# Attention schedule: new slots for the probability-times-value matmuls and for the filler steps that share the miscellaneous PSUM bank

A Trainium2 kernel in raw Bass, reviewed for correctness before it was run.

## The reference

~~~python
import numpy as np
import jax
import jax.numpy as jnp
def _softmax(x, axis=-1):
    return jax.nn.softmax(x, axis=axis)
def _gelu(x):
    return jax.nn.gelu(x, approximate=True)
def _silu(x):
    return jax.nn.silu(x)
def _sigmoid(x):
    return jax.nn.sigmoid(x)
def _layernorm(x, axis=-1, eps=1e-05):
    m = jnp.mean(x, axis=axis, keepdims=True)
    v = jnp.var(x, axis=axis, keepdims=True)
    return (x - m) / jnp.sqrt(v + eps)
def _scatter_add(tgt, idx, src, axis=0):
    return tgt.at[idx].add(src)
def _segment_sum(src, seg, n):
    return jax.ops.segment_sum(src, seg, n)
kernel_name = 'mk_cond_resid_d4_seqx_r4_2487bc'
def setup_inputs(seed: int=0):
    np.random.seed(seed)
    _w = jnp.asarray
    def _rec_inputs():
        import jax
        import jax.numpy as jnp
        _rk = jax.random.key(seed)
        x = -0.0002928 + 1 * jax.random.normal(jax.random.fold_in(_rk, 1), (8, 512, 256), jnp.float32)
        _lenS = 512 - jax.random.randint(jax.random.fold_in(_rk, 7), (8,), 0, max(1, 512 // 4) + 1, jnp.int32)
        _lenS2 = 512 - jax.random.randint(jax.random.fold_in(_rk, 8), (8,), 0, max(1, 512 // 4) + 1, jnp.int32)
        cond_256 = -0.106481 + 1.03144 * jax.random.normal(jax.random.fold_in(_rk, 12), (8, 64), jnp.float32)
        cond_64 = 0.0223021 + 1.01123 * jax.random.normal(jax.random.fold_in(_rk, 13), (8, 64), jnp.float32)
        _validS = jnp.arange(512)[None, :] < _lenS[:, None]
        _validS2 = jnp.arange(512)[None, :] < _lenS2[:, None]
        _causal = jnp.tril(jnp.ones((512, 512), dtype=bool))
        mask_SxS_bk1 = jnp.broadcast_to(_validS[0:1, :], (512, 512))
        return (x, cond_256, cond_64, mask_SxS_bk1)
    x, cond_256, cond_64, mask_SxS_bk1 = _rec_inputs()
    def _L0_cond_setup():
        import jax, jax.numpy as jnp
        import numpy as np
        EPS = 1e-06
        key = jax.random.key(seed)
        ks = jax.random.split(key, 8)
        B, S, E, C = (2, 512, 256, 64)
        x = jax.random.normal(ks[0], (B, S, E), dtype=jnp.float32)
        mask = jnp.triu(jnp.ones((S, S), dtype=bool), k=1)
        conditioning = jax.random.normal(ks[1], (B, C), dtype=jnp.float32)
        sc = 1.0 / np.sqrt(E)
        Wq = jax.random.normal(ks[2], (E, E), dtype=jnp.float32) * sc
        Wk = jax.random.normal(ks[3], (E, E), dtype=jnp.float32) * sc
        Wv = jax.random.normal(ks[4], (E, E), dtype=jnp.float32) * sc
        Wo = jax.random.normal(ks[5], (E, E), dtype=jnp.float32) * sc
        rms_scale = jnp.ones((E,), dtype=jnp.float32)
        Wc = jax.random.normal(ks[6], (2 * E, C), dtype=jnp.float32) * 0.02
        bc = jax.random.normal(ks[7], (2 * E,), dtype=jnp.float32) * 0.02
        return {'x': x, 'mask': mask, 'conditioning': conditioning, 'Wq': Wq, 'Wk': Wk, 'Wv': Wv, 'Wo': Wo, 'rms_scale': rms_scale, 'Wc': Wc, 'bc': bc}
    _L0_cond_all = _L0_cond_setup()
    _L0_cond_in = {k: v for k, v in _L0_cond_all.items() if k in ('Wq', 'Wk', 'Wv', 'Wo', 'rms_scale', 'Wc', 'bc')}
    del _L0_cond_all
    def _L1_cond_setup():
        import jax, jax.numpy as jnp
        import numpy as np
        TOP_K = 2
        EPS = 1e-06
        B, S, H, G, E, M = (2, 512, 256, 64, 8, 512)
        key = jax.random.key(seed)
        ks = jax.random.split(key, 16)
        s_h = 1.0 / np.sqrt(H)
        s_g = 1.0 / np.sqrt(G)
        s_m = 1.0 / np.sqrt(M)
        return {'x': jax.random.normal(ks[0], (B, S, H), jnp.float32), 'genre_embed': jax.random.normal(ks[1], (B, 1, G), jnp.float32), 'rms_w': jnp.ones((H,), jnp.float32), 'wg_W': jax.random.normal(ks[2], (H, E), jnp.float32) * s_h, 'wg_b': jnp.zeros((E,), jnp.float32), 'gg_W': jax.random.normal(ks[3], (G, E), jnp.float32) * s_g, 'gg_b': jnp.zeros((E,), jnp.float32), 'W1': jax.random.normal(ks[4], (E, H, M), jnp.float32) * s_h, 'b1': jnp.zeros((E, M), jnp.float32), 'W2': jax.random.normal(ks[5], (E, M, M), jnp.float32) * s_m, 'b2': jnp.zeros((E, M), jnp.float32), 'W3': jax.random.normal(ks[6], (E, M, H), jnp.float32) * s_m, 'b3': jnp.zeros((E, H), jnp.float32)}
    _L1_cond_all = _L1_cond_setup()
    _L1_cond_in = {k: v for k, v in _L1_cond_all.items() if k in ('rms_w', 'wg_W', 'wg_b', 'gg_W', 'gg_b', 'W1', 'b1', 'W2', 'b2', 'W3', 'b3')}
    del _L1_cond_all
    def _L2_cond_setup():
        import math
        import jax, jax.numpy as jnp
        import numpy as np
        from jax.scipy.linalg import cholesky, solve_triangular
        B, S, D, O, K, R = (4, 2048, 256, 256, 64, 64)
        def build_dct_basis(dim: int, num_bases: int) -> np.ndarray:
            num_bases = min(num_bases, dim)
            positions = np.arange(dim, dtype=np.float32)[None, :]
            modes = np.arange(num_bases, dtype=np.float32)[:, None]
            basis = np.cos(math.pi / float(dim) * (positions + 0.5) * modes)
            basis[0] = basis[0] / math.sqrt(2.0)
            basis = basis * math.sqrt(2.0 / float(dim))
            return basis.astype(np.float32)
        def _orthogonalize_mode_to_rank(raw: jnp.ndarray) -> jnp.ndarray:
            raw = raw.astype(jnp.float32)
            gram = raw.T @ raw
            eye = jnp.eye(raw.shape[1], dtype=jnp.float32)
            chol = cholesky(gram + 0.0001 * eye, lower=True)
            inv_chol = solve_triangular(chol, eye, lower=True)
            q = raw @ inv_chol.T
            signs = jnp.sign(jnp.sum(q * raw, axis=0, keepdims=True))
            signs = jnp.where(signs == 0, jnp.ones_like(signs), signs)
            return q * signs
        key = jax.random.key(seed)
        k1, k2, k3, k4, k5 = jax.random.split(key, 5)
        x = jax.random.normal(k1, (B, S, D), dtype=jnp.float32)
        spectral_coeff = jax.random.normal(k2, (B, K), dtype=jnp.float32)
        rank_coeff = jax.random.normal(k3, (B, R), dtype=jnp.float32)
        input_basis = jnp.asarray(build_dct_basis(D, K))
        diag = min(K, R)
        mode_to_rank = 0.02 * jax.random.normal(k4, (K, R), dtype=jnp.float32)
        mode_to_rank = mode_to_rank.at[:diag, :diag].add(jnp.eye(diag, dtype=jnp.float32))
        output_basis = 0.02 * jax.random.normal(k5, (R, O), dtype=jnp.float32)
        return {'x': x, 'spectral_coeff': spectral_coeff, 'rank_coeff': rank_coeff, 'input_basis': input_basis, 'mode_to_rank': mode_to_rank, 'output_basis': output_basis}
    _L2_cond_all = _L2_cond_setup()
    _L2_cond_in = {k: v for k, v in _L2_cond_all.items() if k in ('input_basis', 'mode_to_rank', 'output_basis')}
    del _L2_cond_all
    def _L3_cond_setup():
        import jax, jax.numpy as jnp
        import numpy as np
        EPS = 1e-08
        def hamilton(q1, q2):
            w1, x1, y1, z1 = (q1[..., i, :] for i in range(4))
            w2, x2, y2, z2 = (q2[..., i, :] for i in range(4))
            w = w1 * w2 - x1 * x2 - y1 * y2 - z1 * z2
            x = w1 * x2 + x1 * w2 + y1 * z2 - z1 * y2
            y = w1 * y2 - x1 * z2 + y1 * w2 + z1 * x2
            z = w1 * z2 + x1 * y2 - y1 * x2 + z1 * w2
            return jnp.stack([w, x, y, z], axis=-2)
        def _normalize(q):
            return q / jnp.sqrt(jnp.sum(q * q, axis=0, keepdims=True) + EPS)
        key = jax.random.key(seed)
        k1, k2, k3, k4 = jax.random.split(key, 4)
        B, T, d_model = (4, 1024, 256)
        quat_dim = d_model // 4
        x = jax.random.normal(k1, (B, T, d_model), dtype=jnp.float32)
        q_left = jax.random.normal(k2, (4, quat_dim), dtype=jnp.float32)
        q_right = jax.random.normal(k3, (4, quat_dim), dtype=jnp.float32)
        spectral_gate = jax.random.uniform(k4, (1, 1, 1, quat_dim), dtype=jnp.float32)
        return {'x': x, 'q_left': q_left, 'q_right': q_right, 'spectral_gate': spectral_gate}
    _L3_cond_all = _L3_cond_setup()
    _L3_cond_in = {k: v for k, v in _L3_cond_all.items() if k in ('q_right', 'spectral_gate')}
    del _L3_cond_all
    return {'x': x, 'cond_256': cond_256, 'cond_64': cond_64, 'mask_SxS_bk1': mask_SxS_bk1, 'L0_cond_Wq': _L0_cond_in['Wq'], 'L0_cond_Wk': _L0_cond_in['Wk'], 'L0_cond_Wv': _L0_cond_in['Wv'], 'L0_cond_Wo': _L0_cond_in['Wo'], 'L0_cond_rms_scale': _L0_cond_in['rms_scale'], 'L0_cond_Wc': _L0_cond_in['Wc'], 'L0_cond_bc': _L0_cond_in['bc'], 'L1_cond_rms_w': _L1_cond_in['rms_w'], 'L1_cond_wg_W': _L1_cond_in['wg_W'], 'L1_cond_wg_b': _L1_cond_in['wg_b'], 'L1_cond_gg_W': _L1_cond_in['gg_W'], 'L1_cond_gg_b': _L1_cond_in['gg_b'], 'L1_cond_W1': _L1_cond_in['W1'], 'L1_cond_b1': _L1_cond_in['b1'], 'L1_cond_W2': _L1_cond_in['W2'], 'L1_cond_b2': _L1_cond_in['b2'], 'L1_cond_W3': _L1_cond_in['W3'], 'L1_cond_b3': _L1_cond_in['b3'], 'L2_cond_input_basis': _L2_cond_in['input_basis'], 'L2_cond_mode_to_rank': _L2_cond_in['mode_to_rank'], 'L2_cond_output_basis': _L2_cond_in['output_basis'], 'L3_cond_q_right': _L3_cond_in['q_right'], 'L3_cond_spectral_gate': _L3_cond_in['spectral_gate']}
def reference(x, cond_256, cond_64, mask_SxS_bk1, L0_cond_Wq, L0_cond_Wk, L0_cond_Wv, L0_cond_Wo, L0_cond_rms_scale, L0_cond_Wc, L0_cond_bc, L1_cond_rms_w, L1_cond_wg_W, L1_cond_wg_b, L1_cond_gg_W, L1_cond_gg_b, L1_cond_W1, L1_cond_b1, L1_cond_W2, L1_cond_b2, L1_cond_W3, L1_cond_b3, L2_cond_input_basis, L2_cond_mode_to_rank, L2_cond_output_basis, L3_cond_q_right, L3_cond_spectral_gate):
    import jax
    import jax.numpy as jnp
    def _L0_cond_ref(x, mask, conditioning, Wq, Wk, Wv, Wo, rms_scale, Wc, bc):
        import jax, jax.numpy as jnp
        import numpy as np
        EPS = 1e-06
        B, S, E = x.shape
        H = 16
        D = E // H
        scale = D ** (-0.5)
        def proj(W):
            return (x @ W.T).reshape(B, S, H, D).transpose(0, 2, 1, 3)
        q, k, v = (proj(Wq), proj(Wk), proj(Wv))
        scores = jnp.einsum('bhsd,bhtd->bhst', q, k) * scale
        scores = jnp.where(mask[None, None, :, :], -jnp.inf, scores)
        attn = jax.nn.softmax(scores, axis=-1)
        out = jnp.einsum('bhst,bhtd->bhsd', attn, v)
        out = out.transpose(0, 2, 1, 3).reshape(B, S, E)
        out = out @ Wo.T
        rms = jnp.sqrt(jnp.mean(out * out, axis=-1, keepdims=True) + EPS)
        xn = out / rms * rms_scale
        mod = jax.nn.silu(conditioning) @ Wc.T + bc
        shift, sc = jnp.split(mod, 2, axis=-1)
        xn = xn * (1.0 + sc[:, None, :]) + shift[:, None, :]
        return xn
    def _L1_cond_ref(x, genre_embed, rms_w, wg_W, wg_b, gg_W, gg_b, W1, b1, W2, b2, W3, b3):
        import jax, jax.numpy as jnp
        import numpy as np
        TOP_K = 2
        EPS = 1e-06
        E = W1.shape[0]
        var = jnp.mean(x * x, axis=-1, keepdims=True)
        xn = rms_w * (x * jax.lax.rsqrt(var + EPS))
        gate = xn @ wg_W + wg_b + (genre_embed @ gg_W + gg_b)
        gate_w = jax.nn.softmax(gate, axis=-1)
        topk_w, topk_i = jax.lax.top_k(gate_w, TOP_K)
        cw = jnp.sum(jax.nn.one_hot(topk_i, E, dtype=x.dtype) * topk_w[..., None], axis=-2)
        h1 = jax.nn.relu(jnp.einsum('bsh,ehm->bsem', x, W1) + b1)
        h2 = jax.nn.relu(jnp.einsum('bsem,emn->bsen', h1, W2) + b2)
        out_e = jnp.einsum('bsen,enh->bseh', h2, W3) + b3
        return jnp.einsum('bseh,bse->bsh', out_e, cw)
    def _L2_cond_ref(x, spectral_coeff, rank_coeff, input_basis, mode_to_rank, output_basis):
        import math
        import jax, jax.numpy as jnp
        import numpy as np
        from jax.scipy.linalg import cholesky, solve_triangular
        B, S, D, O, K, R = (4, 2048, 256, 256, 64, 64)
        def build_dct_basis(dim: int, num_bases: int) -> np.ndarray:
            num_bases = min(num_bases, dim)
            positions = np.arange(dim, dtype=np.float32)[None, :]
            modes = np.arange(num_bases, dtype=np.float32)[:, None]
            basis = np.cos(math.pi / float(dim) * (positions + 0.5) * modes)
            basis[0] = basis[0] / math.sqrt(2.0)
            basis = basis * math.sqrt(2.0 / float(dim))
            return basis.astype(np.float32)
        def _orthogonalize_mode_to_rank(raw: jnp.ndarray) -> jnp.ndarray:
            raw = raw.astype(jnp.float32)
            gram = raw.T @ raw
            eye = jnp.eye(raw.shape[1], dtype=jnp.float32)
            chol = cholesky(gram + 0.0001 * eye, lower=True)
            inv_chol = solve_triangular(chol, eye, lower=True)
            q = raw @ inv_chol.T
            signs = jnp.sign(jnp.sum(q * raw, axis=0, keepdims=True))
            signs = jnp.where(signs == 0, jnp.ones_like(signs), signs)
            return q * signs
        mtr = _orthogonalize_mode_to_rank(mode_to_rank).astype(x.dtype)
        proj = jnp.einsum('bsd,kd->bsk', x, input_basis.astype(x.dtype))
        proj = proj * spectral_coeff[:, None, :]
        hidden = jnp.einsum('bsk,kr->bsr', proj, mtr)
        hidden = hidden * rank_coeff[:, None, :]
        out = jnp.einsum('bsr,ro->bso', hidden, output_basis.astype(x.dtype))
        return out
    def _L3_cond_ref(x, q_left, q_right, spectral_gate):
        import jax, jax.numpy as jnp
        import numpy as np
        EPS = 1e-08
        def hamilton(q1, q2):
            w1, x1, y1, z1 = (q1[..., i, :] for i in range(4))
            w2, x2, y2, z2 = (q2[..., i, :] for i in range(4))
            w = w1 * w2 - x1 * x2 - y1 * y2 - z1 * z2
            x = w1 * x2 + x1 * w2 + y1 * z2 - z1 * y2
            y = w1 * y2 - x1 * z2 + y1 * w2 + z1 * x2
            z = w1 * z2 + x1 * y2 - y1 * x2 + z1 * w2
            return jnp.stack([w, x, y, z], axis=-2)
        def _normalize(q):
            return q / jnp.sqrt(jnp.sum(q * q, axis=0, keepdims=True) + EPS)
        B, T, d_model = x.shape
        quat_dim = d_model // 4
        x_quat = x.reshape(B, T, 4, quat_dim)
        x_spectral = jnp.fft.fft(x_quat, axis=1)
        x_filtered = jnp.fft.ifft(x_spectral * spectral_gate, axis=1).real.astype(x.dtype)
        q_left_n = _normalize(q_left)
        q_right_n = _normalize(q_right)
        conj_sign = jnp.array([1.0, -1.0, -1.0, -1.0], dtype=x.dtype)[:, None]
        q_right_conj = q_right_n * conj_sign
        x_right = hamilton(x_filtered, q_right_conj)
        x_rotated = hamilton(q_left_n, x_right)
        return x_rotated.reshape(B, T, d_model)
    x = x + _L0_cond_ref(x, mask_SxS_bk1, cond_256, L0_cond_Wq, L0_cond_Wk, L0_cond_Wv, L0_cond_Wo, L0_cond_rms_scale, L0_cond_Wc, L0_cond_bc)
    x = x + _L1_cond_ref(x, cond_256[:, None, :], L1_cond_rms_w, L1_cond_wg_W, L1_cond_wg_b, L1_cond_gg_W, L1_cond_gg_b, L1_cond_W1, L1_cond_b1, L1_cond_W2, L1_cond_b2, L1_cond_W3, L1_cond_b3)
    x = x + _L2_cond_ref(x, cond_256, cond_64, L2_cond_input_basis, L2_cond_mode_to_rank, L2_cond_output_basis)
    x = x + _L3_cond_ref(x, cond_256, L3_cond_q_right, L3_cond_spectral_gate)
    return x
_drawn_inputs = setup_inputs
def setup_inputs(seed=0):
    import zlib
    import numpy as np
    out = dict(_drawn_inputs(seed))
    spreads = {'L0_cond_rms_scale': (1.0, 0.2),
     'L1_cond_rms_w': (1.0, 0.2),
     'L1_cond_wg_b': (0.0, 0.1),
     'L1_cond_gg_b': (0.0, 0.1),
     'L1_cond_b1': (0.0, 0.484),
     'L1_cond_b2': (0.0, 0.337),
     'L1_cond_b3': (0.0, 0.1)}
    factors = {}
    for name, (base, spread) in spreads.items():
        noise = np.random.default_rng([zlib.crc32(name.encode()), seed]).standard_normal(out[name].shape)
        drawn = base * np.exp(spread * noise) if base else spread * noise
        out[name] = jnp.asarray(drawn.astype(out[name].dtype))
    for name, factor in factors.items():
        out[name] = (out[name] * factor).astype(out[name].dtype)
    return out
~~~

## The kernel before

This version passed the check below.

Parts that the change does not touch are left out, as marked.

~~~python
import struct
import numpy as np
from contextlib import ExitStack
import concourse.bass as bass
import concourse.mybir as mybir
F32 = mybir.dt.float32
F32R = mybir.dt.float32r
BF16 = mybir.dt.bfloat16
U8 = mybir.dt.uint8
I32 = mybir.dt.int32
U32 = mybir.dt.uint32
ALU = mybir.AluOpType
ACT = mybir.ActivationFunctionType
AX = mybir.AxisListType
P = 128
B, S, E = 8, 512, 256
H = 16
D = E // H
C = 64
NX = 8
M = 512
KT = E // P
ST = S // P
NT = B * ST
GH = 4
NG = H // GH
GROUPS = B * NG
PARTS = 3
FIRST_SENDS = ((0, 2, 4), (1, 3), (5,)), ((1,), (), (4,))
FIRST_KEY_SENDS = ((0, 0),), ((5, 0), (2, 1), (3, 1))
FIRST_PROJECTS = range(2, 6)
PAIRS = [(0, 0), (1, 0), (0, 1), (1, 1), (0, 2), (2, 0)]
KQ = len(PAIRS) * D
ROW_PAIRS = 4
KR = ROW_PAIRS * D
ROW_HEADS = (0, 2, 1, 3)
ROW_BANKS = (0, 1, 2, 7)
STACK_STEPS = 3
MASKED = -7.0 * 2.0 ** 125
TWO_MINUS_ONES = struct.unpack("<f", struct.pack("<I", 0xBF80BF80))[0]
SEEDED_HEADS = (3,), (0,), (3,), (0,)
SHIFTS = 2
FLOOR = -1.0e38
TW = 256
TT = TW // P
TOPK = 2
NTILES = B * S * TOPK // TW + NX - 1
REGION = B * S + TW
NULL_ROW = NX * REGION
LOST_ROW = NULL_ROW + TW
RW = E + 2
KB = 64
BETA = 3
HT = M // P
CW = 512
NS, NL, NY, ROWS_FIRST = 7, 4, 3, 5
QD = E // 4
W_COLS = ((0, KT * M), (KT * M, (KT + HT) * M), ((KT + HT) * M, (KT + HT) * M + HT * E))
W_ALL = W_COLS[2][1]
B_ALL = 2 * HT + E
CHUNKS = NX * W_ALL // CW
CHUNK_BUFFERS = 3
WARM = 12
MATRIX_PAUSE = 0
ONE_BANK = ("project", "project_v", "modulation", "maxima_rows", "project_o", "turn_x1", "gate", "place")
APART = 2
KNOWN = B - 2
EARLY = (KNOWN * S * TOPK - NX * (TW - 1)) // TW
LATE = NTILES - EARLY
assert EARLY % 2 == 0
HALVES = EARLY // 2, (LATE + 1) // 2
TABLE_PARTS = 5
# ... lines 73 to 86 left out
    def at(self, stage, before=0):
        return self.sem, self.value[stage] - before
class Queue:
    def __init__(self, engine):
        self.engine, self.seen = engine, {}
    def wait_ge(self, sem, value):
        if value > self.seen.get(sem.name, 0):
            self.seen[sem.name] = value
            self.engine.wait_ge(sem, value)
def slot_of(h):
    g, hh = divmod(h, GH)
    return hh // 2 * (H // 2) + g * (GH // 2) + hh % 2
def pair_rows(half, r):
    if r < ROW_PAIRS:
        first, step = half * KR + r, ROW_PAIRS
    else:
        first, step = (KR, KR // 2)[half] + r - ROW_PAIRS, len(PAIRS) - ROW_PAIRS
    return slice(first, first + (D - 1) * step + 1, step)
def shift_rows_of(half):
    return slice(0, SHIFTS) if half else slice(KQ, KQ + SHIFTS)
def bank_free(order):
    cols = 0
    for step in reversed(order):
        if step[0] in ONE_BANK:
            return False
        if step[0] in ("layer1", "layer2", "layer3"):
            return True
        cols += step[0] == "col"
        if cols == APART:
            return True
    return True
def bank_read(order):
    last = next(step[0] for step in reversed(order) if step[0] in ONE_BANK + ("logits", "ranks"))
    return last not in ("gate", "place")
def chain(b, out, attention=False):
    def bank():
        while attention and not bank_free(out.order):
            yield
    apart = 2 if b == B - 1 else 1
    if b == 0:
        out.append(("shift_rows", b))
    for st in range(ST):
        yield
        out.append(("square_o", b, st))
    out.append(("residual", b))
    for _ in range({KNOWN - 1: 11, KNOWN: 16, B - 1: 6}.get(b, 8)):
        yield
    for st in range(ST):
        out.append(("scale", b, st))
        yield
    out.append(("normalised", b))
    for _ in range({KNOWN - 1: 3, B - 1: 10}.get(b, 5)):
        yield
    out.append(("keep", b))
    for k in range(KT):
        yield
        yield from bank()
        out.append(("turn_x1", b, k))
    for st in range(ST):
        out.append(("square_x1", b, st))
        yield
    out.append(("root_x1", b))
    for _ in range(4):
        yield
    yield from bank()
    out.append(("gate", b))
    yield
    out.append(("logits", b))
    for _ in range(7 if b == B - 1 else 2):
        yield
    for step in ("gate_max", "gate_exp", "gate_norm"):
        out.append((step, b))
        for _ in range(1 if step == "gate_exp" else apart):
            yield
    for k in range(TOPK):
        out.append(("pick", b, k))
        for _ in range(apart):
            yield
        out.append(("picked", b, k))
        if k == 0:
            for _ in range(apart):
                yield
    out.append(("count", b))
    if b + 1 < B:
        out.append(("shift_rows", b + 1))
    for _ in range(4 if b == KNOWN - 1 else 6):
        yield
    yield from bank()
    out.append(("place", b))
    yield
    out.append(("ranks", b))
    if b == B - 1:
        out.append(("pads",))
    tables = [("table", int(b == B - 1), part) for part in range(TABLE_PARTS)] if b in (KNOWN - 1, B - 1) else []
    out.append(("slot", b, 0))
    for _ in range(2):
        yield
        out.extend(tables[:1])
        del tables[:1]
    for k in range(TOPK):
        out.append(("index", b, k))
        if k + 1 < TOPK:
            out.append(("slot", b, k + 1))
        else:
            yield
            yield
        out.append(("weight", b, k))
        for st in range(ST):
            out.append(("scatter", b, k, st))
            if st % 2:
                yield
                out.extend(tables[:1])
                del tables[:1]
def matrices(out):
    out.append(("gram",))
    yield
    for j in range(KB - 1):
        out.append(("eliminate", j))
        yield
    for n in range(BETA + 3):
        out.append(("orthogonalise", n))
        yield
    for q in range(2):
        out.append(("norm", q))
        yield
        for n in range(BETA + 1):
            out.append(("root", q, n))
            yield
        out.append(("unit", q))
    out.append(("gate_quat",))
    for i in range(4):
        out.append(("right", i))
        yield
    for i in range(4):
        for k in range(4):
            out.append(("left", i, k))
            if k % 2:
                yield
    for j in range(4):
        out.append(("spread", j))
        yield
    out.append(("basis_copy",))
    for i in range(4):
        out.append(("basis_quat", i))
        yield
    out.append(("basis_done",))
    out.append(("ranked", 0))
    yield
    out.append(("mixed", 0))
    yield
    for b in range(2):
        out.append(("combined", b))
        yield
def attention_order(out):
    def project_steps(b):
        return [("project", b, qk, half) for qk in range(2) for half in range(2)]
    def value_steps(b):
        steps = [("project_v", b, st) for st in range(ST)]
        for n in reversed(range(STACK_STEPS if b else 0)):
            steps.insert(n + 1, ("stack", b, n))
        return steps
    def finish_steps(b):
        return [("project_o", b, st) for st in range(ST)] + [("chain", b)]
    chains, todo, rests, parted = [], [], [], []
    def work_off():
        step = todo.pop(0)
        if step[0] == "chain":
            chains.append(chain(step[1], out, True))
        else:
            out.append(step)
            if step[0] == "project":
                rests.append(("rest",) + step[1:])
        if todo and todo[0][0] in ("stack", "chain"):
            work_off()
    for half in range(2):
        for qk in range(2):
            step = ("project", 0, qk, half)
            if (qk, half) in ((1, 0), (0, 1)):
                out.append(("masks", half))
            out.extend((step, ("rest",) + step[1:]))
            if qk:
                out.append(("send_key", half, 0))
            out.append(("part",) + step[1:])
        out.append(("send_key", half, 1))
        for qk, part in ((0, 0), (0, 1), (1, 0), (0, 2), (1, 2)):
            out.append(("send", qk, half, part))
    out.append(("constants",))
    out.extend(value_steps(0))
    first_rows = [(i, hh, st) for n in range(2) for i in range(2) for st in range(ST) for hh in (2 * n, 2 * n + 1)]
    for i in range(GROUPS + 3):
        b = i // NG
        if i % NG == 0 and b + 1 < B:
            todo[:0] = project_steps(b + 1)
        if i % NG == 2 and b + 1 < B:
            todo += value_steps(b + 1)
        if i == 2:
            todo += [("prepare",), ("modulation",)]
        for k in range(ST):
            if i % NG == 2 and k == 2 and 0 <= b - 1 < B - 1:
                todo += finish_steps(b - 1)
            g, kt = (i - 2, k - 2) if k > 1 else (i - 3, ST - 2 + k)
            if 2 <= i < GROUPS:
                out.append(("rows", i, k))
            for n in range(GH):
                if i < 2:
                    found = first_rows[(i * ST + k) * GH + n]
                    out.extend((("one_row", *found), ("row", *found)))
                elif i < GROUPS:
                    out.append(("row", i, ROW_HEADS[n], k))
                if n == 0 and ((i, k) == (1, 2) or k == 0 and 2 <= i <= GROUPS):
                    out.append(("split_maxima", i - 1))
                if 0 <= i - 2 < GROUPS:
                    out.append(("col", i - 2, k, n))
                    if i == 2 and k % 2 == 0 and n == 2:
                        out.append(("clear", i - 2, k, 0))
                if (i, k, n) == (GROUPS + 2, 0, 2):
                    for m in range(HT):
                        out.append(("layer1", 0, m))
                if n == 1 and k % 2 == 0 and 0 <= g < GROUPS:
                    out.append(("weigh", g, kt))
                    out.append(("weigh", g, kt + 1))
                if i * ST + k in FIRST_PROJECTS and n == 1 and i < 2:
                    work_off()
                if n == (3 if i < 2 else 0) and rests:
                    step = rests.pop(0)
                    out.append(step)
                    parted.append(("part",) + step[1:])
                if n == 2 and parted:
                    out.append(parted.pop(0))
                if 0 <= i - 3 < GROUPS:
                    if (k, n) == (1, 1):
                        out.append(("normalise", i - 3))
                    elif (k, n) == (1, 3):
                        out.append(("divide", i - 3))
                    elif (k, n) == (2, 0) and i % 2 == 0:
                        out.append(("turn_back", i - 3))
                if (i < GROUPS or i < GROUPS + 2 and n % 2) and chains and next(chains[0], chains) is chains:
                    chains.pop(0)
                if n == 1 and k % 2 and i >= 2 and todo and todo[0][0] != "project" and bank_read(out.order):
                    work_off()
                if (i, k, n) == (1, 2, 2) or (k, n) == (0, 3) and 2 <= i <= GROUPS:
                    out.append(("maxima_rows", i - 1))
            n, step = divmod((i - 1) * ST + k, 2)
            for name, c in ((("store_chunk", n - 2), ("split_chunk", n - 1), ("fetch_chunk", n)), ())[step]:
                if 0 <= c < CHUNKS:
                    out.append((name, c))
            if k == 3 and i == GROUPS - NG // 2:
                out.append(("first_weights",))
            if (i, k) == (GROUPS, 1):
                out.append(("near",))
                for j in range(2):
                    out.extend((("fetch_rows", j), ("fetch_biases", j)))
                out.append(("fetch_rows", 2))
                for layer in range(3):
                    out.append(("fetch_weights", layer, 0))
            if (i, k) == (GROUPS + 1, 2):
                out.append(("turn", 0))
            if (i, k) == (GROUPS + 1, 3):
                out.append(("stacks",))
                for layer in range(3):
                    out.append(("fetch_weights", layer, 1))
            if todo and i >= 2 and (k or i > GROUPS) and bank_read(out.order):
                work_off()
    out.extend(todo)
    return chains
def expert_order(out, side, later):
    def fetch(layer, j):
        if j < NTILES:
            out.append(("fetch_weights", layer, j))
    def fetch_rows(j):
        if j < NTILES:
            out.extend((("fetch_rows", j), ("fetch_biases", j)))
    def add_output(j, tt):
        if j >= 0:
            out.append(("add", j, tt))
    def small_step(matrix):
        if next(later, out) is out and matrix:
            next(side, out)
    out.extend((("experts", "transfers"), ("fetch_biases", 2)))
    for j in range(3, ROWS_FIRST):
        fetch_rows(j)
    out.append(("quaternions",))
    fetch(0, 2)
    for j in range(NTILES):
        for m in range(HT):
            out.append(("layer2", j, m))
            small_step(m % 2 == 0)
            if (j, m) == (0, 1):
                out.extend((("experts", "engines"), ("turn", 1)))
        fetch(1, j + 2)
        add_output(j - 1, TT - 1)
        for m in range(HT):
            if j + 1 < NTILES:
                out.append(("layer1", j + 1, m))
            small_step(m == 1)
        fetch(0, j + 3)
        for tt in range(TT):
            out.append(("layer3", j, tt))
            small_step(tt == 0)
        fetch(2, j + 2)
        if j:
            fetch_rows(j - 1 + ROWS_FIRST)
        for tt in range(TT - 1):
            add_output(j, tt)
        if j + 2 < NTILES:
            out.append(("turn", j + 2))
    add_output(NTILES - 1, TT - 1)
    assert next(side, out) is out and next(later, out) is out
    for pair in range(1, B // 2 + 1):
        for step in ("ranked", "mixed"):
            if pair < B // 2:
                out.append((step, pair))
        if pair > 1:
            out.extend((("combined", 2 * pair - 2), ("combined", 2 * pair - 1)))
def final_order(out):
    for b in range(NL):
        out.append(("fetch_x2", b))
    for k in range(KT):
        out.append(("turn_x2", 0, k))
    for b in range(B):
        for k in range(KT if b + 1 < B else 0):
            out.append(("turn_x2", b + 1, k))
        for st in range(ST):
            out.append(("last", b, st))
        if b + NL < B:
            out.append(("fetch_x2", b + NL))
        out.append(("store", b))
def stages(order, name):
    return [tuple(at) for step, *at in order if step == name]
def build(nc, d, out):
    with ExitStack() as ctx:
        _build(nc, ctx, d, out)
def _build(nc, ctx, d, out):
    V, A, G, T = nc.vector, nc.scalar, nc.gpsimd, nc.tensor
    first, second, third = [], [], []
    side = []
    pieces = matrices(side)
    class Writer:
        def __init__(self):
            self.order = first
        def append(self, step):
            self.order.append(step)
        def extend(self, steps):
            self.order.extend(steps)
    writer = Writer()
    def piece_by_piece():
        for _ in range(MATRIX_PAUSE):
            yield
        for _ in pieces:
            writer.extend(side)
            side.clear()
            yield
        writer.extend(side)
        side.clear()
    def later(chains):
        for rest in chains:
            yield from rest
        for st in range(ST):
            writer.append(("project_o", B - 1, st))
            yield
        yield from chain(B - 1, writer)
    chains = attention_order(writer)
    writer.order = second
    expert_order(writer, piece_by_piece(), later(chains))
    final_order(third)
    order = first + second + third
    phase = ExitStack()
    def sb(name, shape, dt=F32):
        return phase.enter_context(nc.sbuf_tensor(name, shape, dt))
    def lasting(name, shape, dt=F32):
        return ctx.enter_context(nc.sbuf_tensor(name, shape, dt))
    bank = [ctx.enter_context(nc.psum_tensor(f"bank{i}", [P, 512], F32)) for i in range(8)]
    ident = lasting("ident", [P, P])
    empty = lasting("empty", [P, TT, RW])
    table = lasting("table", [P, 3 * NTILES], I32)
    mtrT = lasting("mtrT", [P, P])
    cond_cols = lasting("cond_cols", [P, 2, B // 2])
    below = lasting("below", [KB, KB])
    elim = lasting("elim", [P, 2 * KB])
    raw = lasting("raw", [KB, 2, KB])
    pivot = lasting("pivot", [KB, 8])
    with nc.sbuf_tensor("stacks0", [P, 2, H, S], BF16) as stacks0:
        pass
    w0 = lasting("w0", [P, W_ALL // CW, 2, CW], F32R)
    with ExitStack() as before:
        x2T = [before.enter_context(nc.sbuf_tensor(f"x2T{i}", [P, KT, S], F32)) for i in range(2)]
        fin = [before.enter_context(nc.sbuf_tensor(f"fin{i}", [P, ST, E], F32)) for i in range(2)]
        x2b = [before.enter_context(nc.sbuf_tensor(f"x2b{i}", [P, ST, E], F32)) for i in range(NL)]
    upper = lasting("upper", [P, P], BF16)
    ones = lasting("ones", [P, P], BF16)
    xw = lasting("xw", [P, ST, RW])
    rows2 = lasting("rows2", [P, TT, RW])
    biases1 = lasting("biases1", [P, B_ALL])
    x1T = lasting("x1T", [P, KT, S])
    xin = [lasting(f"xin{i}", [P, ST, E]) for i in range(2)]
    osb = lasting("osb", [P, ST, E])
    oT_last = lasting("oT_last", [P, NG // 2, S])
    wo = lasting("wo", [P, NG // 2, E])
    squared = [lasting(f"squared{i}", [P, E], BF16) for i in range(2)]
    gain_shift = [lasting(f"gain_shift{i}", [P, 2 * E]) for i in range(2)]
    gain, shift = ([a[:, n * E:(n + 1) * E] for a in gain_shift] for n in range(2))
    wg = lasting("wg", [P, KT, NX])
    rmsw = lasting("rmsw", [P, KT])
    ggw = lasting("ggw", [C + 2, NX])
    condR = lasting("condR", [C + 2, B])
    ssq = lasting("ssq", [P, 4, ST])
    newton = lasting("newton", [P, 4, ST])
    ints = lasting("ints", [P, 2 * NX + NT + 1 + 2 * sum(HALVES)], I32)
    flts = lasting("flts", [P, 2 * NX + NT + 1 + 2 * sum(HALVES)])
    gt = lasting("gt", [P, 8, ST, NX])
    gs = lasting("gs", [P, 8, ST])
    cnt = lasting("cnt", [P, ST, NX], BF16)
    logits = lasting("logits", [P, ST + 1, NX])
    ranks = lasting("ranks", [P, 2 * ST, NX])
    run = [lasting(f"run{i}", [P, ST + 1, NX]) for i in range(2)]
    idx = [lasting(f"idx{i}", [P, TOPK, ST], U32) for i in range(2)]
    tb = lasting("tb", [P, 8, NX])
    tbi = lasting("tbi", [P, NX], I32)
    ends = lasting("ends", [P, NX], I32)
    tj = lasting("tj", [P, 2, LATE, NX])
    tv = lasting("tv", [P, 5, LATE])
    loaded = lasting("loaded", [P, NTILES + 2])
    wqk = sb("wqk", [P, 2, KT, E])
    wv = sb("wv", [P, KT, E])
    xT = [sb(f"xT{i}", [P, KT, S]) for i in range(2)]
    parts = [sb(f"parts{i}", [P, 2, PARTS, S], BF16) for i in range(2)]
    rest = [sb(f"rest{i}", [P, S]) for i in range(2)]
    identb = sb("identb", [P, P], BF16)
    mneg = sb("mneg", [P, 2, ST, S], BF16)
    qst = [stacks0[:, 0], sb("qst1", [P, H, S], BF16)]
    kst = [stacks0[:, 1], sb("kst1", [P, H, S], BF16)]
    vaug = [sb(f"vaug{i}", [P, ST, H, D + 1]) for i in range(2)]
    junk = [sb(f"junk{i}", [P, S], BF16) for i in range(2)]
    rowmax = [sb(f"rowmax{i}", [P, GH, ST]) for i in range(2)]
    m2 = [sb(f"m2_{i}", [P, ST, P], BF16) for i in range(2)]
    mrow = [sb(f"mrow{i}", [GH * SHIFTS, S], BF16) for i in range(2)]
    pt = [sb(f"pt{i}", [P, S]) for i in range(12)]
    turned = [sb(f"turned{i}", [P, 16, 32]) for i in range(2)]
    rden = [sb(f"rden{i}", [P, 16]) for i in range(2)]
# ... lines 526 to 555 left out
    split_dram = nc.dram_tensor("split_parts", (B, 2, PARTS, H // 8 * P, S), BF16, kind="Internal").ap()
    modulation_dram = nc.dram_tensor("modulations", (B, 2 * E), F32, kind="Internal").ap()
    x2_dram = nc.dram_tensor("x2", (B * S + TW, E), F32, kind="Internal").ap()
    split_weights = nc.dram_tensor("split_weights", (NX, P, W_ALL // CW, 2, CW), U32, kind="Internal").ap()
    routed = nc.dram_tensor("routed", (LOST_ROW + P, RW), F32, kind="Internal").ap()
    def sem(name):
        return ctx.enter_context(nc.semaphore(name))
    def signal(name, events, step=1):
        return Signal(sem(name), events, step)
    def of(name):
        return stages(order, name)
    projects, rows_at, cols_at = of("project"), of("row"), of("col")
    b_st = [(b, st) for b in range(B) for st in range(ST)]
    projected = signal("projected", projects)
# ... lines 570 to 572 left out
    col_scored = signal("col_scored", cols_at)
    weighed = signal("weighed", of("weigh"))
    max_turned = signal("max_turned", of("maxima_rows"))
    o_projected = signal("o_projected", of("project_o"))
# ... lines 577 to 610 left out
    PICKS = {"gate_max": 1, "gate_norm": 2, "pick": 2, "picked": 2, "index": 1}
# ... lines 612 to 614 left out
    TABLE = 4, 7, 3, 4, 6
    tables = Count(sem("tables"), [(s, TABLE[s[2]] + ((0, 0, 0, 0, 5), (1, 1, 0, 0, 0))[s[1]][s[2]]) for s in order if s[0] == "table"])
    MATRIX = {"gram": 2, "eliminate": 3, "norm": 3, "unit": 1,
              "gate_quat": 1, "right": 4, "left": 2, "spread": 4, "basis_copy": 1, "basis_quat": 5, "basis_done": 1,
              "ranked": 1, "combined": 1}
    ROOT = (1,) + (4,) * BETA
    ORTHOGONAL = (2,) + ROOT[1:] + (3, 3)
# ... lines 622 to 637 left out
    CHOICE = {"logits": 2, "gate_max": 1, "gate_norm": 1, "pick": 3, "picked": 2, "count": 1, "ranks": 7, "slot": 1, "index": 3,
# ... lines 639 to 642 left out
    ROOTED = {"shift_rows": ST, "residual": 2 + 4 * BETA, "normalised": ST, "root_x1": 2 + 4 * BETA}
# ... lines 644 to 667 left out
    CONSTANTS = 29
    MASKS = 4
    CHANGED = 2 * NTILES
    N_ENDS = NX
    N_SMALL, N_COND, N_WO, N_QUAT = 9, 4, 2 * GH, 7
    PREPARED = 1 + KT + 3
    misc_stages = ("project", "project_v", "modulation", "maxima_rows", "project_o", "turn_x1", "gate", "place", "gram",
                   "eliminate", "turn", "mixed", "combined", "turn_x2")
    misc_users = [s for s in order if s[0] in misc_stages and s[:2] != ("project_v", 0)]
# ... lines 677 to 685 left out
    row_place = {at: n for n, at in enumerate(rows_at)}
    seeded = signal("seeded", [(gi, kt, hh) for gi, kt, hh in cols_at if gi and hh in SEEDED_HEADS[kt]])
    project_place = {at: n for n, at in enumerate(projects)}
    hidden_users = [s for s in order if s[0] in ("layer1", "layer2", "last")]
    hidden_place = {s: n for n, s in enumerate(hidden_users)}
    outs_place = {at: n for n, at in enumerate(of("layer3"))}
    def evicted(step):
        name, *at = step
        at = tuple(at)
        if name in ("gram", "eliminate", "combined"):
            return matrix.at(step, 1 if name == "gram" else 0)
        return {"project": rests, "project_v": v_ready, "modulation": gains, "maxima_rows": max_rows, "project_o": o_ready,
                "turn_x1": x1T_ready, "gate": logits_ready, "place": ranks_ready, "mixed": mixed_ready, "turn": rows_split,
                "turn_x2": x2T_whole, "last": summed}[name].at(at)
# ... lines 700 to 716 left out
    LAST_GROUP = GROUPS - 1
# ... lines 718 to 963 left out
    def tensor_program(engine):
# ... lines 965 to 1018 left out
        for step in order:
            name, *at = step
            if name == "project":
                b, qk, half = at
                ps = take(misc_bank(step))
# ... lines 1024 to 1050 left out
            elif name == "col":
                gi, kt, hh = at
                b, at_slot = gi // NG, slot_of(gi % NG * GH + hh)
                stack = slice(0, P) if hh // 2 else slice(0, KQ + SHIFTS)
                n = col_place[gi, kt, hh]
                ps = bank[3 + n % 2]
                seed = (gi, kt, hh) in seeded.value
                if seed:
                    pe.wait_ge(*seeded.at((gi, kt, hh)))
                else:
                    pe.wait_ge(*(exped.at(cols_at[n - 2]) if n >= 2 else v_ready.at((0, ST - 1))))
                pe.wait_ge(dma_mrow[gi % 2], 2 * 16 * (gi // 2 + 1))
                pe.wait_ge(constants_made, CONSTANTS)
                limit = seed or (gi, kt, hh) in cleared.value
                product = T.matmul(ps[:, :], kst[b % 2][stack, at_slot, kt * P:(kt + 1) * P], qst[b % 2][stack, at_slot, :],
                                   start=not seed, stop=limit, skip_group_check=seed)
                if not limit:
                    pe.wait_ge(masks_made, MASKS)
                    product = T.matmul(ps[:, :], identb[:, :], mneg[:, 1, kt, :], start=False, stop=True)
                product.then_inc(col_scored.sem, 1)
            elif name == "weigh":
                gi, kt = at
                b = gi // NG
                if kt == 0 and gi:
                    pe.wait_ge(*normal.at((gi - 1,), 2 + (gi - 1) % 2))
                pe.wait_ge(masks_made, MASKS)
                pe.wait_ge(*v_ready.at((b, ST - 1)))
                pe.wait_ge(constants_made, CONSTANTS)
                pe.wait_ge(*exped.at((gi, kt - kt % 2 + 1, GH - 1)))
                if (gi, kt, 0) in cleared.value:
                    pe.wait_ge(*cleared.at((gi, kt, 0)))
                for hh in range(GH):
                    h = gi % NG * GH + hh
                    product = T.matmul(bank[5][32 * hh:32 * hh + D + 1, :], vaug[b % 2][:, kt, h, :],
                                       pt[col_place[gi, kt, hh] % len(pt)][:, :], start=(kt == 0), stop=(kt == ST - 1))
                product.then_inc(weighed.sem, 1)
            elif name == "maxima_rows":
# ... lines 1088 to 1188 left out
    def scalar_program(engine):
# ... lines 1190 to 1194 left out
        for step in order:
            name, *at = step
            if name == "project":
                b, qk, half = at
                ps, _ = misc_bank(step)
# ... lines 1200 to 1238 left out
            elif name == "col":
                gi, kt, hh = at
                n = col_place[gi, kt, hh]
                act.wait_ge(*col_scored.at((gi, kt, hh)))
                if n >= len(pt):
                    act.wait_ge(*weighed.at(cols_at[n - len(pt)][:2]))
                A.activation(pt[n % len(pt)][:, :], bank[3 + n % 2][:, :], ACT.Exp, scale=float(D) ** -0.5).then_inc(exped.sem, 1)
                after = cols_at[n + 2] if n + 2 < len(cols_at) else None
                if after in seeded.value:
                    act.wait_ge(masks_made, MASKS)
                    act.wait_ge(*exped.at((gi, kt, hh)))
                    A.activation(bank[3 + n % 2][:, :], mneg[:, 1, after[1], :], ACT.Copy).then_inc(seeded.sem, 1)
            elif name == "project_o":
# ... lines 1252 to 1350 left out
    def vector_program(engine):
# ... lines 1352 to 1358 left out
        def side_stage(step):
# ... lines 1360 to 1416 left out
            elif name == "right":
                i, = at
                R = (((0, 1), (1, 1), (2, 1), (3, 1)), ((1, -1), (0, 1), (3, -1), (2, 1)),
# ... lines 1420 to 1423 left out
            elif name == "left":
                i, k = at
                L = (((0, 1), (1, -1), (2, -1), (3, -1)), ((1, 1), (0, 1), (3, -1), (2, 1)),
# ... lines 1427 to 1463 left out
        for step in order:
            name, *at = step
            if name == "rest":
                b, qk, half = at
                n = project_place[b, qk, half]
                ps, _ = misc_bank(("project", *at))
                dve.wait_ge(*projected.at((b, qk, half)))
                dve.wait_ge(*high.at((b, qk, half)))
# ... lines 1472 to 1522 left out
            elif name == "clear":
                gi, kt, hh = at
                pr = pt[col_place[gi, kt, hh] % len(pt)]
                dve.wait_ge(*exped.at((gi, kt, hh)))
                dve.wait_ge(masks_made, MASKS)
                V.scalar_tensor_tensor(pr[:, :], mneg[:, 1, kt, :], -MASKED, pr[:, :], ALU.add, ALU.min).then_inc(cleared.sem, 1)
            elif name == "normalise":
                gi, = at
# ... lines 1531 to 1864 left out
def kernel(**inputs):
# ... lines 1866 to 1894 left out
    d = {n[3:]: nc.dram_tensor(n, v.shape, mybir.dt.from_np(v.dtype), kind="ExternalInput").ap()
         for n, v in arrays.items()}
    out = nc.dram_tensor("out", (B * S, E), F32, kind="ExternalOutput").ap()
# ... lines 1898 to 1901 left out
~~~

## The change

The change rebalances the TensorE stream in the attention phase. Each pair of `weigh` steps now runs at the start of an odd `k`, right after that trip's `rows` matmuls, instead of between the score columns of an even `k`. The extra `work_off()` slot at `n == 1` moves from odd to even `k`, so projections and other fillers stay away from the weighing. The aim is a steadier supply of scores to the ScalarE exponentials, with the same work and the same number of filler slots.

~~~diff
--- before.py
+++ after.py
@@ -283,11 +283,14 @@
             todo += [("prepare",), ("modulation",)]
         for k in range(ST):
             if i % NG == 2 and k == 2 and 0 <= b - 1 < B - 1:
                 todo += finish_steps(b - 1)
-            g, kt = (i - 2, k - 2) if k > 1 else (i - 3, ST - 2 + k)
             if 2 <= i < GROUPS:
                 out.append(("rows", i, k))
+            g, kt = (i - 2, 0) if k == 3 else (i - 3, 2)
+            if k % 2 and 0 <= g < GROUPS:
+                out.append(("weigh", g, kt))
+                out.append(("weigh", g, kt + 1))
             for n in range(GH):
                 if i < 2:
                     found = first_rows[(i * ST + k) * GH + n]
                     out.extend((("one_row", *found), ("row", *found)))
@@ -301,11 +304,8 @@
                         out.append(("clear", i - 2, k, 0))
                 if (i, k, n) == (GROUPS + 2, 0, 2):
                     for m in range(HT):
                         out.append(("layer1", 0, m))
-                if n == 1 and k % 2 == 0 and 0 <= g < GROUPS:
-                    out.append(("weigh", g, kt))
-                    out.append(("weigh", g, kt + 1))
                 if i * ST + k in FIRST_PROJECTS and n == 1 and i < 2:
                     work_off()
                 if n == (3 if i < 2 else 0) and rests:
                     step = rests.pop(0)
@@ -321,9 +321,9 @@
                     elif (k, n) == (2, 0) and i % 2 == 0:
                         out.append(("turn_back", i - 3))
                 if (i < GROUPS or i < GROUPS + 2 and n % 2) and chains and next(chains[0], chains) is chains:
                     chains.pop(0)
-                if n == 1 and k % 2 and i >= 2 and todo and todo[0][0] != "project" and bank_read(out.order):
+                if n == 1 and k % 2 == 0 and i >= 2 and todo and todo[0][0] != "project" and bank_read(out.order):
                     work_off()
                 if (i, k, n) == (1, 2, 2) or (k, n) == (0, 3) and 2 <= i <= GROUPS:
                     out.append(("maxima_rows", i - 1))
             n, step = divmod((i - 1) * ST + k, 2)
~~~

## The check

The check is the build for the chip, then a run in the instruction-level simulator with its race detector on. The run must end, and the outputs must be finite and agree with the reference within bounds. The ways it can end:

A. it passes
B. a data race: two accesses to the same memory (SBUF, PSUM or DRAM) that nothing orders, a PSUM bank conflict among them
C. a semaphore race: a wait that different increments can meet, or an increment or clear that is not ordered with a wait and can change what the wait sees
D. deadlock or hang: instructions wait on each other for ever, whether the build finds the cycle, the simulator stops, or the run times out
E. NaN or inf turns up in an output or on the way
F. wrong values: finite, but they differ from the reference by more than the check allows
G. a read of memory that was never written or still holds another tile's data, or an access out of bounds
H. the build refuses the kernel: no space, an operand or instruction that the hardware rules do not allow, or a check of the builder such as low-precision accumulation
I. the chip stops the program with an error

## The review, before the run

All engines walk one list, `order`. A wait is safe when its producer stands earlier in that list. The check is therefore which pairs of steps have swapped places.

**`pt` ring (12 buffers).** Column n waits for `weighed.at(cols_at[n - len(pt)][:2])`.
- Column (i-2,3,0) needs weigh (i-2,0), now at (i, k=3) before the `n` loop.
- Column (i-2,1,0) needs weigh (i-3,2), now at (i, k=1) before the `n` loop.
- Column (i-2,2,·) needs weigh (i-3,3), also at k=1.

Every producer is earlier, though with little slack. Safe.

**Bank 5.** Weigh (i-2,0) waits for `normal.at((gi - 1,), ...)`. Normalise (i-3) is at (i,1,1), after weigh (i-3,3) and before k=3. Safe.

**`cleared`.** The clears are at (2,0,2) and (2,2,2). Their weighs are at (2,3) and (3,1). Safe.

**`weighed` values.** The order within `weigh` is unchanged, so the counts stand.

**Chains and the misc bank.** The filler slots become (0,1), (1,end), (2,1), (2,end), (3,end), with `maxima_rows` at (0,3).
- Take r = 0 at i = 4b+3. Chains now start alternately at r = 10 and r = 12.
- `gate` lands at r = 43 or 45 and `logits` one slot later.
- `place` lands at r = 59 or 61 and `ranks` one slot later.
- `maxima_rows` is at r = 35, 51 and 67, so it never falls between such a pair. `bank_read` skips the filler after `place`.
- Chain 6 still starts at r = 8, so its position in the expert phase is unchanged. Safe.

**`project_o` for b=6.** It moves to (30,2,1). `turn_back` of group 27 is at (30,2,0), just before. Safe.

**`vaug` (two buffers, `vaug[b % 2]`).** This place deserves the least trust. `value_steps(b+1)` is queued at i = 4b+2 and overwrites the buffer of batch b-1. The last readers are weighs (4b-1,2) and (4b-1,3), which have kt = 2 and 3 of g = i-3.
- Before: these weighs were at (4b+2,0,1) and the first `project_v` at (4b+2,1,1), so the reader came first.
- After: the first `project_v` is at (4b+2,0,1) and the weighs are at the start of k=1. The order is reversed.

The first case is i=6. `project_v` (2,0) refills `vaug[0]` while weighs (3,2) and (3,3) are still ahead in the list.

The eviction code is not shown. If it waits for the whole previous use of the buffer, `weighed` of (3, ST-1), there is a cycle:
1. `maxima_rows` (5) at (6,0,3) needs the one misc bank, so TensorE waits for `v_ready` of (2,0).
2. That eviction waits for weigh (3,3).
3. Weigh (3,3) stands behind `maxima_rows` in TensorE's own stream.

If ScalarE evicts, it stops even earlier: columns need `exped` from two columns back, and the exponentials queue behind the blocked eviction.

A wait per slice, `weighed` of (3, st), would survive. Slice 0 was last read by weigh (3,0) at (5,3), and `project_v` (2,1) comes at (6,1,end), after the weighs. The mirror wait on the reading side is coarse, `pe.wait_ge(*v_ready.at((b, ST - 1)))`, which suggests a coarse wait here too.

**A second swap.** `layer1` of tile 0 at (34,0,2) used to follow weigh (31,2) and (31,3) at (34,0,1). It now precedes them at (34,1). Any expert bank or buffer handover that waits for the last weighing, or relies on TensorE order to imply it, breaks here. That code is hidden as well.

**Numerics, shapes, operands.** Accumulation order and operands are unchanged, so F, G, E and H have little ground.

Chances: A 36%, B 6%, C 1%, D 52%, E 1%, F 2%, G 1%, H 1%, I 0%.

Forecast: D

## The result

The version deadlocked.

~~~text
DeadlockException: Deadlock detected!
simulate(): machine quiescent with 13 timeline(s) still parked — deadlock:
  core 0 I-13809: parked on SemWait { wait: SyncWait { sync_type: semaphore, id: 193, ant_name: Some("dma_chunk1"), wait_mode: sem_ge_imm, wait_value: Some(64), wait_reg: None }, receive_overhead_ns: 35 }
  core 0 I-13811: parked on DeviceAcquire { device: Engine { engine: Pool, component: WAIT_STAGE }, role: OTHER, parts: DeviceParts { mask: 65535, mode: 0 } }
  core 0 I-13813: parked on DeviceAcquire { device: Engine { engine: Pool, component: WAIT_STAGE }, role: OTHER, parts: DeviceParts { mask: 65535, mode: 0 } }
  core 0 I-13815: parked on DeviceAcquire { device: Engine { engine: Pool, component: WAIT_STAGE }, role: OTHER, parts: DeviceParts { mask: 65535, mode: 0 } }
  core 0 I-13817: parked on DeviceAcquire { device: Engine { engine: Pool, component: WAIT_STAGE }, role: OTHER, parts: DeviceParts { mask: 65535, mode: 0 } }
  core 0 I-16385: parked on SemWait { wait: SyncWait { sync_type: semaphore, id: 120, ant_name: Some("v_ready"), wait_mode: sem_ge_imm, wait_value: Some(9), wait_reg: None }, receive_overhead_ns: 12 }
  core 0 I-218: parked on SemWait { wait: SyncWait { sync_type: semaphore, id: 122, ant_name: Some("max_rows"), wait_mode: sem_ge_imm, wait_value: Some(6), wait_reg: None }, receive_overhead_ns: 0 }
  core 0 I-5979: parked on SemWait { wait: SyncWait { sync_type: semaphore, id: 105, ant_name: Some("weighed"), wait_mode: sem_ge_imm, wait_value: Some(16), wait_reg: None }, receive_overhead_ns: 8 }
  core 0 I-5981: parked on DeviceAcquire { device: Engine { engine: Activation, component: WAIT_STAGE }, role: OTHER, parts: DeviceParts { mask: 65535, mode: 0 } }
  core 0 I-5983: parked on DeviceAcquire { device: Engine { engine: Activation, component: WAIT_STAGE }, role: OTHER, parts: DeviceParts { mask: 65535, mode: 0 } }
  core 0 I-5985: parked on DeviceAcquire { device: Engine { engine: Activation, component: WAIT_STAGE }, role: OTHER, parts: DeviceParts { mask: 65535, mode: 0 } }
  core 0 I-5987: parked on DeviceAcquire { device: Engine { engine: Activation, component: WAIT_STAGE }, role: OTHER, parts: DeviceParts { mask: 65535, mode: 0 } }
  core 0 I-9817: parked on SemWait { wait: SyncWait { sync_type: semaphore, id: 103, ant_name: Some("row_scored"), wait_mode: sem_ge_imm, wait_value: Some(101), wait_reg: None }, receive_overhead_ns: 11 }
  Core 0: ACT waits for PE, PE waits for ACT.
[cut]
~~~

## The repair

A later version passed the same check. Against the failing version:

~~~diff
--- before.py
+++ after.py
@@ -271,23 +271,23 @@
         for qk, part in ((0, 0), (0, 1), (1, 0), (0, 2), (1, 2)):
             out.append(("send", qk, half, part))
     out.append(("constants",))
     out.extend(value_steps(0))
     first_rows = [(i, hh, st) for n in range(2) for i in range(2) for st in range(ST) for hh in (2 * n, 2 * n + 1)]
     for i in range(GROUPS + 3):
         b = i // NG
         if i % NG == 0 and b + 1 < B:
             todo[:0] = project_steps(b + 1)
-        if i % NG == 2 and b + 1 < B:
-            todo += value_steps(b + 1)
         if i == 2:
             todo += [("prepare",), ("modulation",)]
         for k in range(ST):
+            if i % NG == 2 and k == 1 and b + 1 < B:
+                todo += value_steps(b + 1)
             if i % NG == 2 and k == 2 and 0 <= b - 1 < B - 1:
                 todo += finish_steps(b - 1)
             if 2 <= i < GROUPS:
                 out.append(("rows", i, k))
             g, kt = (i - 2, 0) if k == 3 else (i - 3, 2)
             if k % 2 and 0 <= g < GROUPS:
                 out.append(("weigh", g, kt))
                 out.append(("weigh", g, kt + 1))
             for n in range(GH):
~~~

## Which parts matter

Each of these was run through the same check:

- only the part of the repair at lines 285 to 285 (from `if i % NG == 2 and k == 2 and 0 <= b - 1 < B - 1:`) of the failing version: was refused by the build ("AssertionError:  /   line 1900, in kernel: build(nc, d, out) /   line 420, in build: _build(nc, ctx, d, out)")

## Why

The fault is a swap in the common list `order`. `project_v` (2,0), which refills `vaug[0]`, now stands before the last two `weigh` steps that read that buffer.

Before the change, trip i=6 ran weigh (3,2) and (3,3) at k=0, n=1. The spare slot followed at k=1, n=1, through `if n == 1 and k % 2 and i >= 2`. The change moved both:
- The weighs go to the start of odd k, with `g, kt = (i - 2, 0) if k == 3 else (i - 3, 2)`.
- The slot goes to even k, with `if n == 1 and k % 2 == 0 and i >= 2`.

`todo += value_steps(b + 1)` still ran at the start of i=6, and the projections of batch 2 were already worked off. The list therefore reads:
1. (6,0,1): `project_v` (2,0).
2. (6,0,3): `maxima_rows` (5).
3. (6,1), before the n loop: weigh (3,2), then weigh (3,3).

The tool's numbers fit this order.
- `weighed` counts one per weigh, four per group, so 16 is weigh (3,3). ScalarE is parked on it. The first column exponential that could also want 16 is (4,2,0), but it first waits for a score that TensorE issues only in (6,2). The wait therefore belongs to the eviction of `project_v` (2,0), the refill of `vaug[0]`.
- `v_ready` at 9 is `project_v` (2,0), after four slices each for batches 0 and 1. The next user of the miscellaneous bank is `maxima_rows` (5), so TensorE waits there.
- `row_scored` at 101 is the first row of (6,1), at one count per row and 16 per trip. TensorE had passed the rows of (6,0) and not reached those of (6,1).
- `max_rows` at 6 is the eviction of `maxima_rows` (5), which was never issued.

TensorE thus waits at `maxima_rows` (5) for ScalarE's eviction. ScalarE waits for weigh (3,3), which stands behind `maxima_rows` (5) in TensorE's own stream. The tool says the same: "ACT waits for PE, PE waits for ACT." Trip i=2 does not hang because batch 1 is the first user of `vaug[1]`.

The repair is one move in two halves. It deletes the queueing at the start of i and adds `if i % NG == 2 and k == 1 and b + 1 < B:` with `todo += value_steps(b + 1)` inside the k loop. The slot at (6,0,1) then finds no `project_v`. The first one comes at the end of (6,1), after both weighs. The wait on `weighed` now looks back in the list, so this is a cure and no guard was weakened.

The run of the added lines alone was refused by the build with an `AssertionError`. In that version the value steps of batches 1 to 7 are queued twice, and batch 2's early copy still stands at (6,0,1). The deletion is therefore needed too. The deletion alone is not run; it would leave the `project_v` steps of batches 1 to 7 unqueued.

At i=2 the repair also puts `prepare` and `modulation` ahead of the value steps. That has nothing to do with the cycle.

The evidence does not show the eviction's own wait line, the text of the assertion, or what should have fed Pool's `dma_chunk1` wait. That last wait is outside the cycle the tool names.

## On a chip

The fault would hang a chip as well, because the cycle consists of real semaphore waits in the streams of two engines. The Trainium skill, "PSUM — Partial Sum Buffer", says that ScalarE's queue is strict FIFO and that matmuls start and complete in program order, so weigh (3,3) could not pass the blocked `maxima_rows`. No chip run is shown.

## The review in hindsight

The review was right. The deciding step was to compare, for `vaug[b % 2]`, the place of the last readers with the place of the refill before and after the change: "The order is reversed." It named i=6, `project_v` (2,0), weigh (3,3) and `maxima_rows` (5). The tool's values 16, 9 and 6 match these.

One branch is wrong: "If ScalarE evicts, it stops even earlier". ScalarE does evict, yet TensorE still reaches `maxima_rows` (5). Columns (4,0,2) and (4,0,3) need the exponentials of (4,0,0) and (4,0,1), which stand before the blocked eviction. The seed for (4,0,3) is issued in the step of (4,0,1). The first column starved by the eviction is (4,1,0), and it stands behind the weighs. The bank handover is therefore the essential link.

The second suspicion, `layer1` of tile 0 ahead of the last weighs, is closed by the repair. It keeps that order and passes.

## What to carry to other kernels

When a shared step list is rescheduled, check each double buffer for the place of its last reader against the place of the next refill, and do so from the first trip that reuses a buffer. A refill that waits for its last reader but is listed ahead of it deadlocks if some step between them on the reader's engine needs the refill's result, here through a shared PSUM bank. When steps are moved to cure this, remove the old queueing as well: the added lines alone were refused by the build.
